# Channel-paired spatial attention, signed 1, 3 and 5 convolutions, gated sum

A Trainium2 kernel in Tile, and a series of changes to it. Each change is traced through the code, then its result is given.

Two images of 64 channels share the 128 partitions, and each pair's 4096 positions are handled as 8 blocks of 512 queries against 32 key tiles of 128. For each step TensorE writes scores into a two-bank PSUM tile of `ps_s`, ScalarE takes exponentials into tag "e" of `ep`, TensorE accumulates the weighted values in the two `acc` banks, and most of the exponentials are added into `self.es`. Small products such as mean scores, early columns and unary sums pass through tag "m" of `ps_m`, which has two slots, and the convolutions and the gate of finished blocks are placed between attention steps by `plan`. The first pair has a special start that computes two score tiles before its mean is subtracted. Dependencies between tiles are turned into semaphores by the framework, the main part stands under `tc.manual_schedule()`, and a counted range check selects a fallback that subtracts maxima.

## The inputs

The reference program's inputs, by name, type and shape:

~~~text
x: float32 [8, 64, 64, 64]
L0_conv_wq: float32 [64, 64]
L0_conv_bq: float32 [64]
L0_conv_wk: float32 [64, 64]
L0_conv_bk: float32 [64]
L0_conv_wv: float32 [64, 64]
L0_conv_bv: float32 [64]
L1_conv_move1: float32 [1, 64, 1, 1]
L1_conv_w1: float32 [64, 64, 1, 1]
L1_conv_cb1: float32 [64]
L1_conv_gamma1: float32 [64]
L1_conv_beta1: float32 [64]
L1_conv_rm1: float32 [64]
L1_conv_rv1: float32 [64]
L1_conv_move3: float32 [1, 64, 1, 1]
L1_conv_w3: float32 [64, 64, 3, 3]
L1_conv_cb3: float32 [64]
L1_conv_gamma3: float32 [64]
L1_conv_beta3: float32 [64]
L1_conv_rm3: float32 [64]
L1_conv_rv3: float32 [64]
L1_conv_move5: float32 [1, 64, 1, 1]
L1_conv_w5: float32 [64, 64, 5, 5]
L1_conv_cb5: float32 [64]
L1_conv_gamma5: float32 [64]
L1_conv_beta5: float32 [64]
L1_conv_rm5: float32 [64]
L1_conv_rv5: float32 [64]
L1_conv_gw: float32 [64, 16]
L1_conv_gb: float32 [64]
~~~

## The kernel

This version passes the check below. Parts that the changes do not touch are left out, as marked.

~~~python
from contextlib import ExitStack
import concourse.bass as bass
import concourse.tile as tile
from concourse import mybir
from concourse._compat import with_exitstack
from concourse.masks import make_identity
F32 = mybir.dt.float32
BF16 = mybir.dt.bfloat16
I32 = mybir.dt.int32
AF = mybir.ActivationFunctionType
ALU = mybir.AluOpType
AX = mybir.AxisListType
PSUM = bass.MemoryType.PSUM
P = 128
C = 64
HH = 64
N = HH * HH
KS = (1, 3, 5)
QB = 512
NQ = N // QB
NK = N // P
ROWS = QB // HH
SPLIT = [slice(0, 224), slice(224, QB)]
H = C
BN_EPS = 1e-5
TAPS = [[(r, c) for r in range(k) for c in range(k)] for k in KS]
FIRST = [0, 1, 10, 35]
DRAM_TILES = (5, 11, 17, 23)
PARTS = ((slice(0, 384), 1), (slice(384, QB), 4))
LOW, HIGH = 1e-20, 1e20
@with_exitstack
def conv_seq_kernel(ctx, tc, x, wqv, wk, wv, w1, w3, w5, wtap, gw, out):
# ... lines 33 to 37 left out
    cp = ctx.enter_context(tc.tile_pool(name="const", bufs=1))
    xp = ctx.enter_context(tc.tile_pool(name="xp", bufs=2))
    bp = ctx.enter_context(tc.tile_pool(name="blocks", bufs=10))
    ep = ctx.enter_context(tc.tile_pool(name="ep", bufs=5))
    fp = ctx.enter_context(tc.tile_pool(name="fp", bufs=1))
    sm = ctx.enter_context(tc.tile_pool(name="small", bufs=2))
    dp = ctx.enter_context(tc.tile_pool(name="dram", bufs=2, space=bass.MemoryType.DRAM))
    ps_s = ctx.enter_context(tc.tile_pool(name="ps_s", bufs=2, space=PSUM))
    ps_a = ctx.enter_context(tc.tile_pool(name="ps_a", bufs=1, space=PSUM))
    ps_m = ctx.enter_context(tc.tile_pool(name="ps_m", bufs=2, space=PSUM))
    def m_tile(name):
        return ps_m.tile([P, QB], F32, tag="m", name=name)
    def x_tile(name):
        return xp.tile([P, N], F32, tag="x", name=f"x_{name}")
# ... lines 52 to 57 left out
    wqv_s = cp.tile([P, P + 21], F32, tag="wqv", name="wqv_s")
    wq_s, vec = wqv_s[:, 0:P], wqv_s[:, P:]
    wk_s = cp.tile([P, P], F32, tag="wk", name="wk_s")
    wv_s = cp.tile([P, P], F32, tag="wv", name="wv_s")
    gw_s = cp.tile([P, P], F32, tag="gw", name="gw_s")
    w_all = xp.tile([P, 35 * C], F32, tag="x", name="w_all")
    w_tap = xp.tile([P, FIRST[3], C], F32, tag="v", name="w_tap")
# ... lines 65 to 82 left out
    ones = cp.tile([P, P], F32, tag="ones", name="ones")
    nc.vector.memset(ones, 1.0)
    ident = cp.tile([P, P], F32, tag="ident", name="ident")
    make_identity(nc, ident)
    wu = cp.tile([P, P], F32, tag="wu", name="wu")
    nc.gpsimd.memset(wu, 0.0)
    rec = cp.tile([P, 8], F32, tag="rec", name="rec")
    fit = cp.tile([P, 2, n_pairs * (NQ + 1) + 1], F32, tag="fit", name="fit")
    lim = cp.tile([P, 3], F32, tag="lim", name="lim")
    nc.vector.memset(lim[:, 0:1], -LOW)
    nc.vector.memset(lim[:, 1:2], HIGH)
    wt = cp.tile([P, FIRST[3], C], BF16, tag="wt", name="wt")
    wc = {
        k: cp.tile([P, k + 3, k * C], BF16, tag=f"wc{k}", name=f"wc{k}") for k in KS[1:]
# ... lines 97 to 99 left out
    sy = [[]] + [
        [
            cp.tile([P, HH + k - 1, HH + k - 1], BF16, tag=f"s{k}", name=f"s{k}")
# ... lines 103 to 110 left out
    mm = cp.tile([P, P], F32, tag="mm", name="mm")
    kb = cp.tile([P, 1], F32, tag="kb", name="kb")
    bv2 = cp.tile([P, 1], F32, tag="bv2", name="bv2")
    ngb = cp.tile([P, 1], F32, tag="ngb", name="ngb")
    inv = cp.tile([P, 3], F32, tag="inv", name="inv")
    def warm(n):
        t = m_tile("warm")
        for _ in range(n):
            nc.tensor.matmul(t[:, 0:P], ones, ones, start=True, stop=True)
    def projection():
        t = m_tile("mm_p")
        nc.tensor.matmul(t[:, 0:P], wq_s, wk_s, start=True, stop=True)
        nc.vector.tensor_copy(mm, t[:, 0:P])
    def key_bias():
        t = m_tile("kb_p")
        nc.tensor.matmul(t[:, 0:1], wk_s, bq_s, start=True, stop=True)
        nc.vector.tensor_copy(kb, t[:, 0:1])
# ... lines 128 to 133 left out
    sf = cp.tile([P, 3], F32, tag="sf", name="sf")
    nm = cp.tile([P, 3], F32, tag="nm", name="nm")
    def weight_mean(n):
        one = slice(n, n + 1)
        nc.vector.tensor_reduce(nm[:, one], w_all[:, taps[n]], AX.X, ALU.add, negate=True)
        nc.vector.tensor_scalar(nm[:, one], nm[:, one], 1.0 / (C * KS[n] ** 2), None, ALU.mult)
# ... lines 140 to 145 left out
    scale = cp.tile([P, 3], F32, tag="scale", name="scale")
    frac = cp.tile([P, 3], F32, tag="frac", name="frac")
    sh3 = cp.tile([P, 3], F32, tag="sh3", name="sh3")
    shift = cp.tile([P, 1], F32, tag="shift", name="shift")
# ... lines 150 to 159 left out
    diag = cp.tile([C, 3, C], F32, tag="diag", name="diag")
    nmb = cp.tile([P, 3, C], F32, tag="nmb", name="nmb")
    def mean_rows():
        for n in range(3):
            nc.vector.tensor_scalar(diag[:, n, :], ident[0:C, 0:C], nm[0:C, n : n + 1], None, ALU.mult)
# ... lines 165 to 170 left out
    def centre(n):
        ws = w_tap[:, FIRST[n] : FIRST[n + 1], :]
        nc.vector.tensor_tensor(
            ws, ws, nmb[:, n : n + 1, :].broadcast_to([P, len(TAPS[n]), C]), ALU.add
        )
    def weight_signs(n):
        nc.scalar.activation(
            wt[:, FIRST[n] : FIRST[n + 1], :], w_tap[:, FIRST[n] : FIRST[n + 1], :], AF.Sign
        )
    def tap_row(k, r):
        at = FIRST[k // 2] + k * r
        return wt[:, at : at + k, :].rearrange("p k c -> p (k c)")
    def weight_combinations(k):
# ... lines 184 to 203 left out
        def ends():
            ts(e, g[0], 15.0 if k == 5 else 1.0, None, ALU.mult)
            ts(o, g[k - 1], -15.0 if k == 5 else 4.0, None, ALU.mult)
        steps = [ones_, lambda: twos(2, g)]
        if k == 5:
            steps.append(lambda: twos(4, g[::-1]))
        return steps + [ends]
    class Pair:
        def __init__(self, name, xt):
            self.name, self.x = name, xt
            self.xs = sm.tile([P, 8], F32, tag="xs", name=f"xs_{name}")
            self.q, self.x2, self.s, self.y1, self.acc, self.o = {}, {}, {}, {}, {}, {}
            self.sides = []
            self.es, self.r, self.joint, self.sc, self.gap, self.t = {}, {}, None, None, None, None
        def tile(self, pool, tag, i, shape=(P, QB), dtype=F32):
            return pool.tile(list(shape), dtype, tag=tag, name=f"{tag}_{self.name}_{i}")
        def mean_part(self, c, cols, scalar=False):
            if scalar:
                junk = sm.tile([P, N // 4], BF16, tag="cl", name=f"mean_{self.name}_{c}")
                nc.scalar.activation(
                    junk[:, 0 : cols.stop - cols.start],
                    self.x[:, cols],
                    AF.Identity,
                    accum_out=self.xs[:, c : c + 1],
                )
            else:
                nc.vector.tensor_reduce(self.xs[:, c : c + 1], self.x[:, cols], AX.X, ALU.add)
        def mean_sum(self, parts=4):
            self.xm = self.tile(sm, "xm", 0, (P, 1))
            nc.vector.tensor_reduce(self.xm, self.xs[:, 0:parts], AX.X, ALU.add)
        def mean_scores(self):
            self.pm = m_tile(f"pm_{self.name}")
            for b in range(2):
                nc.tensor.matmul(
                    self.pm[img[b], 0:1], mm[img[b], img[b]], self.xm[img[b]], start=True, stop=True
                )
        def mean_scores_out(self):
            self.mx = self.tile(sm, "mx", 0, (P, 1))
            nc.vector.tensor_scalar(self.mx, self.pm[:, 0:1], 1.0 / N, None, ALU.mult)
            self.nmx = self.tile(sm, "nmx", 0, (P, 1))
            nc.vector.tensor_scalar(self.nmx, self.pm[:, 0:1], -1.0 / N, None, ALU.mult)
        def value_tiles(self):
            self.v = self.tile(xp, "v", 0, (P, NK, P))
            wx = self.wx = self.tile(sm, "wx", 0, (P, C + 2))
            for b in range(2):
                nc.vector.tensor_copy(wx[img[b], 0:C], wv_s[img[b], img[b]])
        def value_weights(self, tiles=True):
            if tiles:
                self.value_tiles()
            nc.vector.tensor_tensor(self.wx[:, C : C + 1], self.mx, kb, ALU.add)
        def early_queries(self, qb):
            q = self.q[qb] = self.tile(sm, "q", qb)
            nc.vector.tensor_copy(q[img[0]], self.pq[0][img[0]])
            nc.scalar.copy(q[img[1]], self.pq[1][img[1]])
        def early_values(self):
            pv = self.pv = acc_banks(f"pv_{self.name}_e")
            for i in range(4):
                for h in range(2):
                    for b in range(2):
                        nc.tensor.matmul(
                            pv[b][img[h], i * C : (i + 1) * C],
                            self.x[img[b], bass.ds(i * P + h * H, H)],
                            self.wx[img[b], 0:C],
                            start=True,
                            stop=True,
                        )
        def early_values_out(self):
            for b in range(2):
                nc.scalar.copy(
                    self.v[:, 0:4, img[b]], self.pv[b][:, 0 : 4 * C].rearrange("p (t c) -> p t c", c=C)
                )
        def early_columns(self):
            nc.vector.tensor_scalar(self.wx[:, C + 1 : C + 2], self.nmx, 1.0 / 8.0, None, ALU.mult)
            pb = misc_banks(f"pb_{self.name}_e")
            for i in range(4):
                for h in range(2):
                    for b in range(2):
                        nc.tensor.matmul(
                            pb[b][img[h], 2 * i : 2 * i + 2],
                            self.x[img[b], bass.ds(i * P + h * H, H)],
                            self.wx[img[b], C : C + 2],
                            start=True,
                            stop=True,
                        )
            self.add = self.tile(sm, "add", 0, (P, 2, 4, 2))
            for b in range(2):
                nc.vector.tensor_copy(
                    self.add[:, b], pb[b][:, 0:8].rearrange("p (t c) -> p t c", c=2)
                )
        def early_exponentials(self, ps, j):
            e = ep.tile([P, 2, QB], F32, tag="e", name=f"e_{self.name}_e{j}")
            for b in range(2):
                nc.scalar.activation(
                    e[:, b, :], ps[:, b, :], AF.Exp, scale=1.0 / 8.0, bias=self.add[:, b, j, 1:2]
                )
            return e
        def early_unary(self):
            self.eu = self.tile(sm, "eu", 0, (P, 2, NK))
            nc.scalar.activation(self.eu[:, :, 0:4], self.add[:, :, :, 0], AF.Exp)
        def mean_to_queries(self, qb):
            q = self.q[qb]
            nc.vector.tensor_scalar(q, q, self.mx, None, ALU.subtract)
        def values(self, g, unary=True):
            pv = ps_s.tile([P, 2, QB], F32, tag="s", name=f"pv_{self.name}_{g}")
            w = C + 1
            for i in range(4):
                for h in range(2):
                    for b in range(2):
                        nc.tensor.matmul(
                            pv[img[h], b, i * w : (i + 1) * w],
                            self.x[img[b], bass.ds((4 * g + i) * P + h * H, H)],
                            self.wx[img[b], 0:w],
                            start=True,
                            stop=True,
# ... lines 318 to 323 left out
            if unary:
                if g == 0:
                    self.eu = self.tile(sm, "eu", 0, (P, 2, NK))
                nc.scalar.activation(
                    self.eu[:, :, 4 * g : 4 * g + 4], pvv[:, :, :, C], AF.Exp
                )
        def unary_part(self, g):
            t = self.tile(sm, "cl", g)
            tv = t.rearrange("p (t b c) -> p b t c", b=2, c=C)
            nc.vector.tensor_tensor(
                tv,
                self.v[:, 4 * g : 4 * g + 4, :].rearrange("p t (b c) -> p b t c", b=2),
                self.eu[:, :, 4 * g : 4 * g + 4].unsqueeze(3).broadcast_to([P, 2, 4, C]),
                ALU.mult,
            )
            if g == 0:
                self.vu = t
            else:
                if g == 1:
                    old, self.vu = self.vu, self.tile(fp, "vu", 0)
                else:
                    old = self.vu
                nc.vector.tensor_tensor(self.vu, old, t, ALU.add)
        def unary_sum(self):
            for w in (2 * P, P):
                nc.vector.tensor_tensor(
                    self.vu[:, 0:w], self.vu[:, 0:w], self.vu[:, w : 2 * w], ALU.add
                )
            su = self.tile(sm, "su2", 0, (P, 2))
            nc.vector.tensor_reduce(su, self.eu, AX.X, ALU.add)
            self.eub = self.tile(sm, "cl", "s")[:, 0:P]
            for b in range(2):
                nc.vector.tensor_scalar(self.eub[:, img[b]], ones[:, 0:C], su[:, b : b + 1], None, ALU.mult)
        def unary_end(self):
            po = self.po = m_tile(f"po_{self.name}")
            nc.tensor.matmul(po[:, 0:1], self.vu[:, 0:P], ones[:, 0:1], start=True, stop=True)
            nc.tensor.matmul(po[:, 1:2], self.eub, ones[:, 0:1], start=True, stop=True)
        def unary_out(self):
            su = self.tile(sm, "su", 0, (P, 1))
            nc.vector.reciprocal(su, self.po[:, 1:2])
            self.check(su, n_pairs * NQ + int(self.name))
            self.ou = self.tile(sm, "ou", 0, (P, 1))
            nc.vector.scalar_tensor_tensor(self.ou, self.po[:, 0:1], su, bv2, ALU.mult, ALU.add)
        def shifted_unary(self):
            u = self.tile(sm, "u", 0, (P, 1))
            nc.vector.tensor_tensor(u, self.mx, kb, ALU.add)
            for b in range(2):
                nc.vector.tensor_scalar(wu[img[b], img[b]], ones[img[b], 0:C], u[img[b]], None, ALU.mult)
            us = self.tile(sm, "us", 0, (P, NQ))
            ux = self.tile(sm, "ux", 0, (P, NQ))
            um = self.tile(sm, "um", 0, (P, NQ))
            def logits(nb, again):
                pu = m_tile(f"pu_{self.name}_{nb}_{again}")
                nc.tensor.matmul(pu, wu, self.x[:, bass.ts(nb, QB)], start=True, stop=True)
                return pu
            for nb in range(NQ):
                nc.vector.tensor_reduce(um[:, nb : nb + 1], logits(nb, 0), AX.X, ALU.max)
            top = self.tile(sm, "top", 0, (P, 1))
            nc.vector.tensor_reduce(top, um, AX.X, ALU.max, negate=True)
            for nb in range(NQ):
                one = slice(nb, nb + 1)
                eu = self.tile(sm, "cl", f"e{nb}")
                nc.scalar.activation(eu, logits(nb, 1), AF.Exp, bias=top, accum_out=us[:, one])
                nc.vector.scalar_tensor_tensor(
                    eu, eu, 1.0, self.x[:, bass.ts(nb, QB)], ALU.mult, ALU.mult, accum_out=ux[:, one]
                )
            su = self.tile(sm, "su", 1, (P, 1))
            xu = self.tile(sm, "xu", 0, (P, 1))
            nc.vector.tensor_reduce(su, us, AX.X, ALU.add)
            nc.vector.tensor_reduce(xu, ux, AX.X, ALU.add)
            nc.vector.reciprocal(su, su)
            nc.vector.tensor_tensor(xu, xu, su, ALU.mult)
            po = m_tile(f"pw_{self.name}")
            nc.tensor.matmul(po[:, 0:1], wv_s, xu, start=True, stop=True)
            self.ou = self.tile(sm, "ou", 0, (P, 1))
            nc.vector.tensor_tensor(self.ou, po[:, 0:1], bv2, ALU.add)
        def check(self, r, i, sides=(0, 1)):
            w = r.shape[-1]
            for side in sides:
                if w <= 8:
                    junk = self.tile(sm, "ck", f"{i}_{side}", (P, 8), BF16)
                else:
                    junk = self.tile(fp, "rc", f"ck_{i}_{side}", dtype=BF16)
                nc.scalar.activation(
                    junk[:, 0:w],
                    r,
                    AF.Sign,
                    bias=lim[:, side : side + 1],
                    scale=1.0 - 2.0 * side,
                    accum_out=fit[:, side, i : i + 1],
                )
        def query_tiles(self, qb, two=None):
            self.pq = (two or misc_banks)(f"pq_{self.name}_{qb}")
# ... lines 417 to 424 left out
        def queries_out(self, qb):
            q = self.q[qb] = self.tile(sm, "q", qb)
            nc.vector.tensor_scalar(q[img[0]], self.pq[0][img[0]], self.mx[img[0]], None, ALU.subtract)
            nc.scalar.activation(q[img[1]], self.pq[1][img[1]], AF.Identity, bias=self.nmx[img[1]])
        def copy_x(self, qb, row):
            self.xc = self.tile(fp, "xc", qb, (P, SPLIT[1].stop - SPLIT[1].start))
# ... lines 431 to 443 left out
        def split_queries_out(self, qb):
            q = self.q[qb] = self.tile(sm, "q", qb)
# ... lines 446 to 448 left out
        def scores(self, qb, j, neg=None, part=(slice(0, QB), 1), exp=True):
# ... lines 450 to 452 left out
            ps = ps_s.tile([P, 2, QB], F32, tag="s", name=f"ps_{name}")
            for i in range(n):
                for h in range(2):
                    for b in range(2):
                        nc.tensor.matmul(
                            ps[img[h], b, i * w : (i + 1) * w],
                            self.x[img[b], bass.ds((n * j + i) * P + h * H, H)],
                            self.q[qb][img[b], cols],
                            start=True,
# ... lines 462 to 465 left out
            if neg is not None:
                for b in range(2):
                    nc.tensor.matmul(ps[:, b, :], ones[img[b], :], neg[img[b], :], start=False, stop=True)
            e = ep.tile([P, 2, QB], F32, tag="e", name=f"e_{name}")[:, :, 0 : n * w]
            nc.scalar.activation(e, ps[:, :, 0 : n * w], AF.Exp, scale=1.0 / 8.0)
            return e
        def weighted(self, qb, j, e, part=(slice(0, QB), 1)):
            cols, n = part
            w = cols.stop - cols.start
            if j == 0:
                self.acc[qb] = acc_banks(f"acc_{self.name}_{qb}_{cols.start}")
            for t in range(n * j, n * j + n):
                at = (t - n * j) * w
                for b in range(2):
                    for h in range(2):
                        nc.tensor.matmul(
                            self.acc[qb][h][img[b], 0:w],
                            self.v[img[h], t, img[b]],
                            e[img[h], b, at : at + w],
                            start=(t == 0),
                            stop=(t == NK - 1),
                        )
        def summed(self, qb, j, e, dram=False):
            if dram and j in DRAM_TILES:
                self.add_in_dram(qb, e, j == DRAM_TILES[0])
            elif j == 0:
                self.first = e
            elif j == 1:
                self.es[qb] = self.tile(sm, "es", qb, (P, 2, QB))[:, :, 0 : e.shape[-1]]
                nc.vector.tensor_tensor(self.es[qb], self.first, e, ALU.add)
            else:
                nc.vector.tensor_tensor(self.es[qb], self.es[qb], e, ALU.add)
        def weighted_out(self, qb, cols=slice(0, QB)):
            acc, w = self.acc.pop(qb), cols.stop - cols.start
            if cols.start == 0:
                self.o[qb] = [self.tile(fp, f"o{h}", qb) for h in range(2)]
            nc.scalar.copy(self.o[qb][0][:, cols], acc[0][:, 0:w])
            nc.vector.tensor_copy(self.o[qb][1][:, cols], acc[1][:, 0:w])
        def add_in_dram(self, qb, e, first=False):
            if first:
                self.sent = self.tile(dp, "es", qb, (4, 32, 4, QB // 2))
            out = self.sent.rearrange("g i q c -> (g i) (q c)")
            e = e.rearrange("p b c -> p (b c)")
            if first:
                nc.gpsimd.dma_start(out=out, in_=e)
            else:
                nc.gpsimd.dma_start(out=out, in_=e, accum_op=ALU.add)
        def send(self, qb):
            self.add_in_dram(qb, self.es.pop(qb))
        def gather(self, qb):
            self.parts = self.tile(ep, "e", f"parts_{qb}", (P, 4, QB // 2))
# ... lines 517 to 521 left out
        def fold_first(self, qb):
            two = [self.parts[:, 2 * i : 2 * i + 2, :] for i in range(2)]
            nc.vector.tensor_tensor(two[0], two[0], two[1], ALU.add)
            self.rc = self.tile(fp, "rc", qb, (P, QB // 2))
        def fold(self, qb):
            parts, f, t = self.parts, self.rc, self.parts[:, 0, :]
            nc.vector.tensor_tensor(f, parts[:, 0, :], parts[:, 1, :], ALU.add)
            nc.vector.transpose(out=t, in_=f)
        def fold_last(self, qb):
            t = self.parts[:, 0, :]
            nc.vector.tensor_reduce(
                rec, t.rearrange("p (k i) -> p k i", i=32), AX.X, ALU.add
            )
            nc.vector.reciprocal(rec, rec)
            nc.vector.transpose(out=self.rc, in_=rec.unsqueeze(2).broadcast_to([P, 8, 32]))
        def spread(self, qb):
            rows = self.tile(dp, "rc", qb, (4, QB // 2))
            nc.sync.dma_start(out=rows, in_=self.rc[0:P:32, :])
            self.r[qb] = self.tile(fp, "r", qb)
# ... lines 541 to 560 left out
        def reciprocals_wide(self, qb, cols):
            if cols.start == 0:
                self.r[qb] = self.tile(fp, "r", qb)
# ... lines 564 to 567 left out
        def added(self, qb, cols=slice(0, QB)):
            if cols.start == 0:
                self.x2[qb] = self.tile(bp, "x2", qb)
            o = self.o[qb]
            nc.vector.tensor_tensor(self.x2[qb][:, cols], o[0][:, cols], o[1][:, cols], ALU.add)
# ... lines 573 to 578 left out
        def check_block(self, qb, side):
            self.check(rec, int(self.name) * NQ + qb, (side,))
        def join_blocks(self):
            y = [self.tile(sm, "cl", f"j{p}", (P, 2 * QB), BF16) for p in (P, C)]
            self.joint = y, self.tile(sm, "es", "j", (P, 2 * QB))
# ... lines 584 to 587 left out
        def signs(self, qb, r0=0, r1=ROWS, copy=nc.sync.dma_start):
            if qb not in self.y1:
                self.y1[qb] = [
                    sm.tile([p, QB], BF16, tag=f"y{p}", bufs=4, name=f"y{p}_{self.name}_{qb}")
# ... lines 592 to 607 left out
        def copy_tile(self):
            self.sc = self.tile(xp, "v", "sc", (P, W5, W5), BF16)
            self.sc3 = self.tile(xp, "x", "sc3", (C, W3, W3), BF16)
# ... lines 611 to 623 left out
            def pairs(rows, r):
                at = min(r, 2)
                fours = rows[:, r - at : r - at + 8, :].rearrange("p (q f) w -> p q (f w)", f=4)
                return fours[:, :, at * w : (at + 2) * w]
            def one(i, r):
                return f[:, i, :, r * w : r * w + w]
            def ends(f):
                return t[:, 2 * k + 2 : 2 * k + 6, :].rearrange("p (q f) w -> p q (f w)", f=2)
# ... lines 632 to 640 left out
                def differences():
                    tt(d, y[:, 0:10, :], y[:, 2:12, :], ALU.subtract)
                    nc.vector.tensor_scalar(d4, d, 4.0, None, ALU.mult)
                def first():
                    tt(f[:, 0], pairs(d, 1), pairs(d4, 3), ALU.subtract)
                    tt(f[:, 1], pairs(d4, 1), pairs(d, 3), ALU.subtract)
                    tt(f[:, 2], pairs(d4, 1), pairs(d4, 3), ALU.subtract)
                def second():
                    stt(f[:, 2], pairs(y, 3), -9.0, f[:, 2], ALU.mult, ALU.add)
                    tt(f[:, 3], pairs(d4, 0), pairs(d4, 4), ALU.add)
                def third():
                    stt(ends(f), pairs(d, 2), -17.0, f[:, 3], ALU.mult, ALU.add)
                    plus_minus(0, one(2, 1), None, one(2, 0))
# ... lines 654 to 660 left out
            def differences():
                tt(d[:, 0:8, :], y[:, 0:8, :], y[:, 2:10, :], ALU.subtract)
                stt(f[:, 0], pairs(y, 1), -4.0, pairs(y, 3), ALU.mult, ALU.add)
                plus_minus(0, one(0, 1), None, one(0, 0))
# ... lines 665 to 672 left out
        def rows5(self, qb):
            y = sy[2][0][:, qb * ROWS : qb * ROWS + 12, :]
            d = [self.tile(fp, f"o{i}", f"d{qb}", (P, 10, W5), BF16) for i in range(2)]
            f = self.tile(fp, "r", f"f{qb}", (P, 4, 2, 2 * W5), BF16)
            self.t5 = self.tile(fp, "t5", qb, (P, 16, W5), BF16)
            self.steps5 = self.combine(5, y, d, f, self.t5)
        def rows3(self, qb):
            y = sy[1][0][:, qb * ROWS : qb * ROWS + 10, :]
            rows = self.tile(fp, "o0", f"d3_{qb}", (P, 14, W3), BF16)
            f = rows[:, 10:14, :].rearrange("p (q f) w -> p q (f w)", q=2).unsqueeze(1)
            d, self.t3 = rows[:, 0:10, :], self.tile(fp, "t3", qb, (P, 12, W3), BF16)
            self.steps3 = self.combine(3, y, d, f, self.t3)
        def row_step(self, qb, k, i):
            if i == 0:
                (self.rows5 if k == 5 else self.rows3)(qb)
            (self.steps5 if k == 5 else self.steps3)[i]()
        def row_copies(self, k):
            if k == 5:
                ec = self.tile(fp, "ec", 0, (P, 4 * W5 + 12 * W3), BF16)
# ... lines 692 to 718 left out
        def sum_tile(self, qb):
            return bp.tile([P, QB], F32, tag="sb", bufs=9, name=f"sb_{self.name}_{qb}")
        def gap_column(self):
            if self.gap is None:
                self.gap, self.n_gaps = self.tile(sm, "gap", 0, (P, 2 * NQ)), 0
            self.n_gaps += 1
            return self.gap[:, self.n_gaps - 1 : self.n_gaps]
        def begin_rows(self, qb):
            self.s[qb] = self.sum_tile(qb)
            nc.scalar.activation(self.s[qb], self.z1, AF.Identity, bias=shift, scale=scale[:, 0:1])
        def hold(self, z, i, n, by, vector=False):
            if self.t is None:
                tile_ = self.tile(fp, "pt", 0, (P, 14, 2 * HH))
# ... lines 732 to 738 left out
        def join(self, z, i, n):
            out = self.t[:, i : i + n, :].rearrange("p n w -> p (n w)")
            nc.vector.scalar_tensor_tensor(out, z, frac[:, 1:2], out, ALU.mult, ALU.add)
# ... lines 742 to 747 left out
        def odd_powers(self):
            for n, by in ((1, 2.0), (2, 0.5)):
                d = self.pairs[:, n, :, 1, :]
                nc.scalar.activation(d, d, AF.Identity, scale=by)
# ... lines 752 to 766 left out
        def rows(self, qb):
            return qb * ROWS, ROWS, self.y1[qb]
        def joint_rows(self, r0, r1):
            y = [t[:, r0 * HH : r1 * HH] for t in self.joint[0]]
            return N // HH - 2 * ROWS + r0, r1 - r0, y
# ... lines 772 to 786 left out
        def convs_out(self, rows, z, n, late=False):
# ... lines 788 to 800 left out
            for h in range(len(z[n])):
                gap = dict(accum_out=self.gap_column()) if n == 2 and (late or h == 1) else {}
                if late and (n, h) == (2, 0):
                    side = self.tile(fp, ("vu", "xc")[len(self.sides)], "late", (P, w))
# ... lines 805 to 812 left out
        def sides_in(self):
            for s, side in self.sides:
                nc.gpsimd.tensor_tensor(s, s, side, ALU.add)
        def gate_mean(self):
            self.ga = self.tile(sm, "ga", 0, (P, 1))
            self.n_mean = self.n_gaps
            nc.vector.tensor_reduce(self.ga, self.gap[:, 0 : self.n_gaps], AX.X, ALU.add)
# ... lines 820 to 831 left out
        def gate(self):
            self.gate_logits()
            self.gate_out()
        def gate_out(self):
            self.gt = self.tile(sm, "gt", 0, (P, 1))
# ... lines 837 to 839 left out
        def store(self, qb, rows, parts=1):
            s, x2, w = self.s.pop(qb), self.x2.pop(qb), QB // parts
            for i in range(parts):
                c = bass.ts(i, w)
                nc.vector.scalar_tensor_tensor(s[:, c], s[:, c], self.gt, x2[:, c], ALU.mult, ALU.add)
                nc.sync.dma_start(out=of[rows, qb * QB + i * w : qb * QB + (i + 1) * w], in_=s[:, c])
    def mix(q, c, one=None, two=None, late=False, then=()):
        seqs = {}
        for b in range(2):
            own, copy = [], []
            if q is not None:
                own += ["q", None, None, None]
            if c is not None:
                t1, t3, t5 = [[(n, i) for i in range(KS[n] ** 2)] for n in range(3)]
                half0, half1 = (own, copy) if b == 0 else (copy, own)
                n0 = (35 + len(own)) // 2 - 10 - len(half0)
                early = max(7 - len(half0), 0) if q is not None else 0
                early = min(early, n0)
                half0 += t5[0:early] + t3[0:3] + t1 + t3[3:] + t5[early:n0]
                half1 += t5[n0:]
            seqs[b, b], seqs[b, 1 - b] = own, copy
        if c is not None:
            p, rows = c
            z, name = {}, f"{p.name}_{rows[0]}"
        if q is not None:
            q[0].query_tiles(q[1])
        last = {}
        for key, seq in seqs.items():
            for at, t in enumerate(seq):
                if t not in ("q", None):
                    last[key, t[0]] = at
        begun = set()
        for at in range(max(len(seq) for seq in seqs.values())):
            for (b, h), seq in sorted(seqs.items(), key=lambda item: (item[0][0] != item[0][1], item[0])):
                t = seq[at] if at < len(seq) else None
                if t is None:
                    continue
                if t == "q":
                    q[0].queries(q[1], b)
                    continue
                n, i = t
                if n not in z:
                    z[n] = (one_bank, one, two)[n](f"z{n}_{name}")[0 : max(n, 1)]
                p.conv_tap(rows, z, b, h, n, i, (b, h, n) not in begun, at == last[(b, h), n])
                begun.add((b, h, n))
            if q is not None and at == 3:
                q[0].queries_out(q[1])
            for n in range(2):
                if c is not None and at == max(last[(b, 0), n] for b in range(2)):
                    p.convs_out(rows, z, n)
        for f, *a in then:
            f(*a)
        if c is not None:
            p.convs_out(rows, z, 2, late)
# ... lines 894 to 901 left out
            def products(k, *names):
                return [((k, n), i, 0.25) for n in names for i in range(k)]
# ... lines 904 to 954 left out
    def one_bank(name):
        return [m_tile(name)]
    def banks(pool, tag):
        def two(name):
            t = pool.tile([P, 2, QB], F32, tag=tag, name=name)
            return [t[:, 0, :], t[:, 1, :]]
        return two
    quarters = [slice(c * N // 4, (c + 1) * N // 4) for c in range(4)]
    score_banks = banks(ps_s, "s")
    def score_tiles(name):
        return [ps_s.tile([P, 2, QB], F32, tag="s", name=f"{name}_{h}")[:, 0, :] for h in range(2)]
    def acc_banks(name):
        return [ps_a.tile([P, QB], F32, tag=f"acc{h}", name=f"{name}_{h}") for h in range(2)]
    def misc_banks(name):
        return [m_tile(f"{name}_{h}") for h in range(2)]
    def rows_of(pr):
        return slice(pr * P, (pr + 1) * P)
    def attend(pairs, early):
        pending = None
        n_blocks = n_pairs * NQ
        def block(g):
            return pairs[g // NQ], g % NQ
        def rows(g):
            return pairs[g // NQ], pairs[g // NQ].rows(g % NQ)
        def plan(g):
            at = {}
            def put(i, f, *a):
                at.setdefault(i, []).append((f, a))
            pr, qb = divmod(g, NQ)
            def nx():
                return pairs[pr + 1]
            if g >= 1:
# ... lines 987 to 990 left out
            def both():
                q = block(g + 1) if g + 1 < n_blocks else None
                mix_rows(q, rows(g - 3) if g >= 3 else None)
            if g >= 1:
                put(0, both)
            if qb == 4 and pr + 1 < n_pairs:
                put(1, lambda: nx().mean_scores())
                put(1, lambda: nx().mean_scores_out())
                put(2, lambda: nx().value_weights())
            if qb == 0 and pr >= 1 or g == 1:
                put(1 if pr else 3, pairs[g // NQ].unary_end)
                put(1 if pr else 3, pairs[g // NQ].unary_out)
            if g == 1:
                put(5, mean_rows_out)
# ... lines 1005 to 1013 left out
            if g >= 1:
# ... lines 1015 to 1019 left out
                put(11, p.check_block, b, 1)
                at0 = 13 if g < n_blocks - 1 else 11
                put(at0, p.added, b)
                put(at0 + 2, p.finish, b)
                put(at0 + (3 if g < n_blocks - 1 else 4), p.signs_wide, b, 2)
                put(at0 + (5 if g < n_blocks - 1 else 6), p.signs_wide, b, 1)
                put(at0 + 7, p.signs, b)
            if g + 2 < n_blocks:
                put(2, lambda: block(g + 2)[0].copy_x(block(g + 2)[1], (g + 2) // NQ * P))
            if 2 <= g < n_blocks - 1:
                p2, b2 = block(g - 2)
                for i in range(5):
# ... lines 1032 to 1062 left out
            if pr + 1 < n_pairs:
                if qb == 2:
                    def begin():
                        pairs[pr + 1] = Pair(str(pr + 1), x_tile(str(pr + 1)))
                    def load(cols):
                        nc.sync.dma_start(out=nx().x[:, cols], in_=xf[rows_of(pr + 1), cols])
# ... lines 1069 to 1076 left out
                if qb >= 4:
# ... lines 1078 to 1081 left out
                    if qb == NQ - 1:
                        put(28, lambda: nx().unary_sum())
            if g == n_blocks - 1:
                put(1, pairs[-1].join_blocks)
            return at
        def plan_last():
            at, (first, _) = {}, PARTS
            for i, steps in plan(n_blocks - 1).items():
                at[i * QB // first[0].stop] = steps
            def put(i, f, *a):
                at.setdefault(i, []).append((f, a))
            p, b = pairs[-1], NQ - 1
            cols = first[0]
            r1 = cols.stop // HH
            put(NK - 5, lambda: mix(None, rows(n_blocks - 3), one_bank, score_banks))
            put(NK - 2, lambda: mix(None, (p, p.joint_rows(0, 6)), one_bank, score_banks))
            put(NK, p.weighted_out, b, cols)
            put(NK + 1, p.added, b, cols)
            put(NK + 1, p.sums_wide, b, first)
            put(NK + 1, p.reciprocals_wide, b, cols)
            put(NK + 2, p.finish, b, cols)
            put(NK + 3, lambda: p.check(p.r[b][:, cols], n_blocks - 1))
            put(NK + 4, p.signs_wide, b, 2, 0, r1)
            put(NK + 5, p.signs_wide, b, 1, 0, r1)
            put(NK + 6, p.signs, b, 0, r1)
            return at
        for g in range(n_blocks):
            pr, qb = divmod(g, NQ)
            last = g == n_blocks - 1
            at = plan_last() if last else plan(g)
            p = pairs[pr]
            parts = PARTS if last else ((slice(0, QB), 1),)
            steps = [(part, j) for part in parts for j in range(NK // part[1])]
            for i, (part, j) in enumerate(steps):
                first = g == 0 and j < len(early)
                e = early[j] if first else p.scores(qb, j, None, part)
                new = (p, (qb, j, e), part)
                if pending is not None:
                    pending[0].weighted(*pending[1], pending[2])
                    pending[0].summed(*pending[1], g < n_blocks - 1)
                for f, a in at.pop(i, ()):
                    f(*a)
                pending = new
            assert not at, at.keys()
        pending[0].weighted(*pending[1], pending[2])
        pending[0].summed(*pending[1])
        p, b = pairs[-1], NQ - 1
        part = PARTS[1]
        cols = part[0]
        r0, r1 = cols.start // HH, ROWS
# ... lines 1132 to 1137 left out
        for n in (2, 1):
            p.signs_wide(b, n, r0, r1, None)
            p.copy_signs(b, n, r0, r1, (nc.vector.tensor_copy, nc.gpsimd.tensor_copy))
        p.signs(b, r0, r1, nc.gpsimd.tensor_copy)
        def acc_bank(h):
            return lambda name: [ps_a.tile([P, QB], F32, tag=f"acc{h}", name=name)]
        def count(side):
            p.check(p.r[b][:, cols], n_pairs * (NQ + 1), (side,))
# ... lines 1146 to 1149 left out
        nb_ = sm.tile([P, 1], F32, tag="nb", name="nb")
        nc.vector.tensor_reduce(nb_, fit, AX.XY, ALU.add)
        nc.vector.tensor_scalar(nb_, nb_, n_pairs * (16.0 * NQ + 2.0) - 16.0 + 2 * QB, None, ALU.is_equal)
        pre = acc_banks("pre")
        for i in range(2):
            nc.tensor.matmul(pre[i], ident, p.x2[i], start=True, stop=False)
        p.gate_out()
        p.sides_in()
        diag_g = sm.tile([P, P], F32, tag="diag_g", bufs=1, name="diag_g")
        nc.scalar.activation(diag_g, ident, AF.Identity, scale=p.gt)
        rows_p = rows_of(n_pairs - 1)
        pb = m_tile("pb")
        nc.tensor.matmul(pb[:, 0:1], ones, nb_, start=True, stop=True)
        for i in range(2):
            nc.tensor.matmul(pre[i], diag_g, p.s[i], start=False, stop=True)
            nc.scalar.copy(p.s[i], pre[i])
            nc.scalar.dma_start(out=of[rows_p, bass.ts(i, QB)], in_=p.s[i])
        p.store(2, rows_p, parts=2)
        good = sm.tile([P, 1], I32, tag="good", name="good")
        nc.vector.tensor_copy(good, pb[:, 0:1])
        for i in range(3, NQ):
            p.store(i, rows_p)
        return good
    with tc.manual_schedule():
# ... lines 1174 to 1183 left out
        first.early_queries(0)
        early = [first.scores(0, j, exp=False) for j in range(2)]
        first.mean_part(1, quarters[1], True)
        first.mean_part(2, quarters[2])
# ... lines 1188 to 1195 left out
        warm(3)
        first.early_values_out()
        first.value_weights(False)
        first.early_columns()
        early = [first.early_exponentials(ps, j) for j, ps in enumerate(early)]
        first.early_unary()
        first.mean_to_queries(0)
        mix((first, 1), None)
        good = attend([first] + [None] * (n_pairs - 1), early)
    n_good = nc.values_load(good[0:1, 0:1])
    with tc.If(n_good < P):
        neg = fp.tile([P, QB], F32, tag="t5", name="neg")
        nc.vector.memset(neg, 0.0)
        with tc.For_i(0, n_pairs * P, P) as row:
            rows = bass.ds(row, P)
            p = Pair("g", load_x("g", rows))
            for c in range(4):
                p.mean_part(c, quarters[c])
            p.mean_sum()
            p.mean_scores()
            p.mean_scores_out()
            p.value_weights()
            p.shifted_unary()
            for g in range(NQ):
                p.values(g, unary=False)
            for qb in range(NQ):
                mix((p, qb), None)
                for h in range(QB // P):
                    part = sm.tile([P, 2, NQ], F32, tag="part", name=f"part_{qb}_{h}")
                    for kb_ in range(NQ):
                        ps = ps_s.tile([P, 2, QB], F32, tag="s", name=f"px_{qb}_{h}_{kb_}")
                        for b in range(2):
                            nc.tensor.matmul(
                                ps[:, b, :],
                                p.q[qb][img[b], bass.ts(h, P)],
                                p.x[img[b], bass.ts(kb_, QB)],
                                start=True,
                                stop=True,
                            )
                        nc.vector.tensor_reduce(part[:, :, kb_], ps, AX.X, ALU.max)
                    nm = sm.tile([P, 2], F32, tag="nmx", name=f"nmx_{qb}_{h}")
                    nc.vector.tensor_reduce(nm, part, AX.X, ALU.max, negate=True)
                    pn = m_tile(f"pn_{qb}_{h}")
                    for b in range(2):
                        nc.tensor.matmul(
                            pn[C * b : C * b + 1, 0:P], nm[:, b : b + 1], ident, start=True, stop=True
                        )
                        nc.vector.tensor_copy(
                            neg[C * b : C * b + 1, bass.ts(h, P)], pn[C * b : C * b + 1, 0:P]
                        )
                for j in range(NK):
                    e = p.scores(qb, j, neg)
                    p.weighted(qb, j, e)
                    p.summed(qb, j, e)
                p.weighted_out(qb)
                p.sums_wide(qb)
# ... lines 1252 to 1265 left out
def kernel(**inputs):
# ... lines 1267 to 1275 left out
    def conv(name):
        return np.asarray(inputs["L1_conv_" + name])
# ... lines 1278 to 1305 left out
    args = [
        nc.dram_tensor(n, a.shape, mybir.dt.from_np(a.dtype), kind="ExternalInput").ap()
        for n, a in arrays.items()
    ]
    res = nc.dram_tensor("out", arrays["in_x"].shape, F32, kind="ExternalOutput").ap()
# ... lines 1311 to 1315 left out
~~~

## The check

Each version is built for the chip and then run in the instruction-level simulator with its race detector on. The run must end, and the outputs must be finite and agree with the reference within bounds. A version can fail by a data race (a PSUM bank conflict among them), a semaphore race, a deadlock, NaN or inf, wrong values, a read of memory that it has not written, or a refusal by the build. The simulator fills memory that was never written with NaN and refuses most reads of bytes that still belong to an earlier tile. Tile gives a tile its slot at its first write; tiles of one tag take their slots in the order in which the code first writes them, while other ready work may be reordered; a deadlock over slots is found when the kernel is built.

## Change 1, to the kernel above

This one passes the check and is taken as given; some later changes start from it.

~~~diff
--- before.py
+++ after.py
@@ -250,6 +250,10 @@
         def value_weights(self, tiles=True):
             if tiles:
                 self.value_tiles()
+            else:
+                nc.vector.tensor_scalar(
+                    self.wx[:, C + 1 : C + 2], self.pm[:, 0:1], -1.0 / (8 * N), None, ALU.mult
+                )
             nc.vector.tensor_tensor(self.wx[:, C : C + 1], self.mx, kb, ALU.add)
         def early_queries(self, qb):
             q = self.q[qb] = self.tile(sm, "q", qb)
~~~

## Change 2, on top of change 1

~~~diff
--- before.py
+++ after.py
@@ -240,6 +240,7 @@
         def mean_scores_out(self):
             self.mx = self.tile(sm, "mx", 0, (P, 1))
             nc.vector.tensor_scalar(self.mx, self.pm[:, 0:1], 1.0 / N, None, ALU.mult)
+        def minus_mean_scores(self):
             self.nmx = self.tile(sm, "nmx", 0, (P, 1))
             nc.vector.tensor_scalar(self.nmx, self.pm[:, 0:1], -1.0 / N, None, ALU.mult)
         def value_tiles(self):
@@ -276,23 +277,23 @@
                 nc.scalar.copy(
                     self.v[:, 0:4, img[b]], self.pv[b][:, 0 : 4 * C].rearrange("p (t c) -> p t c", c=C)
                 )
-        def early_columns(self):
-            nc.vector.tensor_scalar(self.wx[:, C + 1 : C + 2], self.nmx, 1.0 / 8.0, None, ALU.mult)
-            pb = misc_banks(f"pb_{self.name}_e")
-            for i in range(4):
+        def early_columns(self, i0):
+            if i0 == 0:
+                self.add = self.tile(sm, "add", 0, (P, 2, 4, 2))
+            pb = misc_banks(f"pb_{self.name}_e{i0}")
+            for i in range(2):
                 for h in range(2):
                     for b in range(2):
                         nc.tensor.matmul(
                             pb[b][img[h], 2 * i : 2 * i + 2],
-                            self.x[img[b], bass.ds(i * P + h * H, H)],
+                            self.x[img[b], bass.ds((i0 + i) * P + h * H, H)],
                             self.wx[img[b], C : C + 2],
                             start=True,
                             stop=True,
                         )
-            self.add = self.tile(sm, "add", 0, (P, 2, 4, 2))
             for b in range(2):
                 nc.vector.tensor_copy(
-                    self.add[:, b], pb[b][:, 0:8].rearrange("p (t c) -> p t c", c=2)
+                    self.add[:, b, i0 : i0 + 2], pb[b][:, 0:4].rearrange("p (t c) -> p t c", c=2)
                 )
         def early_exponentials(self, ps, j):
             e = ep.tile([P, 2, QB], F32, tag="e", name=f"e_{self.name}_e{j}")
@@ -353,21 +354,21 @@
                 nc.vector.tensor_tensor(
                     self.vu[:, 0:w], self.vu[:, 0:w], self.vu[:, w : 2 * w], ALU.add
                 )
-            su = self.tile(sm, "su2", 0, (P, 2))
-            nc.vector.tensor_reduce(su, self.eu, AX.X, ALU.add)
-            self.eub = self.tile(sm, "cl", "s")[:, 0:P]
+            nc.vector.tensor_reduce(self.vu[:, P : P + 2], self.eu, AX.X, ALU.add)
+        def unary_end(self):
+            self.po = m_tile(f"po_{self.name}")
+            nc.tensor.matmul(self.po[:, 0 : P + 2], ones, self.vu[:, 0 : P + 2], start=True, stop=True)
+        def unary_out(self):
+            po = self.po
+            su, raw = (self.tile(sm, n, 0, (P, 1)) for n in ("su", "raw"))
             for b in range(2):
-                nc.vector.tensor_scalar(self.eub[:, img[b]], ones[:, 0:C], su[:, b : b + 1], None, ALU.mult)
-        def unary_end(self):
-            po = self.po = m_tile(f"po_{self.name}")
-            nc.tensor.matmul(po[:, 0:1], self.vu[:, 0:P], ones[:, 0:1], start=True, stop=True)
-            nc.tensor.matmul(po[:, 1:2], self.eub, ones[:, 0:1], start=True, stop=True)
-        def unary_out(self):
-            su = self.tile(sm, "su", 0, (P, 1))
-            nc.vector.reciprocal(su, self.po[:, 1:2])
+                nc.vector.reciprocal(su[img[b]], po[img[b], P + b : P + b + 1])
             self.check(su, n_pairs * NQ + int(self.name))
+            nc.vector.scalar_tensor_tensor(
+                self.tile(sm, "cl", "o")[:, 0:P], po[:, 0:P], 1.0, ident, ALU.mult, ALU.mult, accum_out=raw
+            )
             self.ou = self.tile(sm, "ou", 0, (P, 1))
-            nc.vector.scalar_tensor_tensor(self.ou, self.po[:, 0:1], su, bv2, ALU.mult, ALU.add)
+            nc.vector.scalar_tensor_tensor(self.ou, raw, su, bv2, ALU.mult, ALU.add)
         def shifted_unary(self):
             u = self.tile(sm, "u", 0, (P, 1))
             nc.vector.tensor_tensor(u, self.mx, kb, ALU.add)
@@ -1000,6 +1001,7 @@
             if qb == 4 and pr + 1 < n_pairs:
                 put(1, lambda: nx().mean_scores())
                 put(1, lambda: nx().mean_scores_out())
+                put(1, lambda: nx().minus_mean_scores())
                 put(2, lambda: nx().value_weights())
             if qb == 0 and pr >= 1 or g == 1:
                 put(1 if pr else 3, pairs[g // NQ].unary_end)
@@ -1154,6 +1156,8 @@
         nb_ = sm.tile([P, 1], F32, tag="nb", name="nb")
         nc.vector.tensor_reduce(nb_, fit, AX.XY, ALU.add)
         nc.vector.tensor_scalar(nb_, nb_, n_pairs * (16.0 * NQ + 2.0) - 16.0 + 2 * QB, None, ALU.is_equal)
+        pb = m_tile("pb")
+        nc.tensor.matmul(pb[:, 0:1], ones, nb_, start=True, stop=True)
         pre = acc_banks("pre")
         for i in range(2):
             nc.tensor.matmul(pre[i], ident, p.x2[i], start=True, stop=False)
@@ -1162,8 +1166,6 @@
         diag_g = sm.tile([P, P], F32, tag="diag_g", bufs=1, name="diag_g")
         nc.scalar.activation(diag_g, ident, AF.Identity, scale=p.gt)
         rows_p = rows_of(n_pairs - 1)
-        pb = m_tile("pb")
-        nc.tensor.matmul(pb[:, 0:1], ones, nb_, start=True, stop=True)
         for i in range(2):
             nc.tensor.matmul(pre[i], diag_g, p.s[i], start=False, stop=True)
             nc.scalar.copy(p.s[i], pre[i])
@@ -1200,10 +1202,12 @@
         warm(3)
         first.early_values_out()
         first.value_weights(False)
-        first.early_columns()
+        first.early_columns(0)
         early = [first.early_exponentials(ps, j) for j, ps in enumerate(early)]
+        first.minus_mean_scores()
+        first.mean_to_queries(0)
+        first.early_columns(2)
         first.early_unary()
-        first.mean_to_queries(0)
         mix((first, 1), None)
         good = attend([first] + [None] * (n_pairs - 1), early)
     n_good = nc.values_load(good[0:1, 0:1])
@@ -1218,6 +1222,7 @@
             p.mean_sum()
             p.mean_scores()
             p.mean_scores_out()
+            p.minus_mean_scores()
             p.value_weights()
             p.shifted_unary()
             for g in range(NQ):
~~~

The change splits early_columns into two halves, computes self.nmx in minus_mean_scores after the early exponentials, rebuilds the unary sums on one ones matmul, and allocates pb earlier. Two things are to be checked: whether raw and su receive each channel's sum and its own image's normaliser from po, and whether tag "m" has slots for both banks of early_columns(0) given where self.pm is last read.

`unary_sum` folds `self.vu` from 512 columns to 128, then stores the two images' sums of `self.eu` in columns 128 and 129. The `ones` matmul gives each row of `po` the partition sums of these 130 columns. Multiplying by `ident` with `accum_out=raw` leaves row p with column p, its channel's sum, and `su[img[b]]` inverts column `P + b`, its own image's. Both arrive correctly.

Tag "m" has 2 slots. `self.pm` keeps one until its last reader, now the `tensor_scalar` of `minus_mean_scores`, called after `early_columns(0)`. There the first matmul gives `pb[0]` the other slot, and the next one, b = 1, needs a slot for `pb[1]`.

Under `tc.manual_schedule()`, as the name says, each engine keeps the code's order, and the Trainium skill's PSUM page makes VectorE's queue strict FIFO. The two `tensor_copy` reads of `pb` stand ahead of that `tensor_scalar`. So `pb[1]` waits for `self.pm`'s slot, the slot for the `tensor_scalar`, that for the copies, and the copies for `pb[1]`'s matmuls. The circle is closed with 2 of 2 slots held.

Verdict: it deadlocks.

Result: the version deadlocked.

~~~text
DeadlockException: Deadlock detected!
Tile pb_0_e0_1_239 (needed by I-241, InstMatmult from kernel.py::287) is waiting for a slot of tag 'm' of pool 'ps_m' (bufs=2); all of that tag's slots are held by pb_0_e0_0_238, pm_0_224.
If the tiles on a line above must be live at the same time, raise bufs= for their tag or give some of them another tag.
  line 1320, in kernel: with tile.TileContext(nc) as tc:
~~~

## Change 3, on top of change 1

~~~diff
--- before.py
+++ after.py
@@ -240,6 +240,7 @@
         def mean_scores_out(self):
             self.mx = self.tile(sm, "mx", 0, (P, 1))
             nc.vector.tensor_scalar(self.mx, self.pm[:, 0:1], 1.0 / N, None, ALU.mult)
+        def minus_mean_scores(self):
             self.nmx = self.tile(sm, "nmx", 0, (P, 1))
             nc.vector.tensor_scalar(self.nmx, self.pm[:, 0:1], -1.0 / N, None, ALU.mult)
         def value_tiles(self):
@@ -276,23 +277,23 @@
                 nc.scalar.copy(
                     self.v[:, 0:4, img[b]], self.pv[b][:, 0 : 4 * C].rearrange("p (t c) -> p t c", c=C)
                 )
-        def early_columns(self):
-            nc.vector.tensor_scalar(self.wx[:, C + 1 : C + 2], self.nmx, 1.0 / 8.0, None, ALU.mult)
-            pb = misc_banks(f"pb_{self.name}_e")
-            for i in range(4):
+        def early_columns(self, i0):
+            if i0 == 0:
+                self.add = self.tile(sm, "add", 0, (P, 2, 4, 2))
+            pb = misc_banks(f"pb_{self.name}_e{i0}")
+            for i in range(2):
                 for h in range(2):
                     for b in range(2):
                         nc.tensor.matmul(
                             pb[b][img[h], 2 * i : 2 * i + 2],
-                            self.x[img[b], bass.ds(i * P + h * H, H)],
+                            self.x[img[b], bass.ds((i0 + i) * P + h * H, H)],
                             self.wx[img[b], C : C + 2],
                             start=True,
                             stop=True,
                         )
-            self.add = self.tile(sm, "add", 0, (P, 2, 4, 2))
             for b in range(2):
                 nc.vector.tensor_copy(
-                    self.add[:, b], pb[b][:, 0:8].rearrange("p (t c) -> p t c", c=2)
+                    self.add[:, b, i0 : i0 + 2], pb[b][:, 0:4].rearrange("p (t c) -> p t c", c=2)
                 )
         def early_exponentials(self, ps, j):
             e = ep.tile([P, 2, QB], F32, tag="e", name=f"e_{self.name}_e{j}")
@@ -353,21 +354,21 @@
                 nc.vector.tensor_tensor(
                     self.vu[:, 0:w], self.vu[:, 0:w], self.vu[:, w : 2 * w], ALU.add
                 )
-            su = self.tile(sm, "su2", 0, (P, 2))
-            nc.vector.tensor_reduce(su, self.eu, AX.X, ALU.add)
-            self.eub = self.tile(sm, "cl", "s")[:, 0:P]
+            nc.vector.tensor_reduce(self.vu[:, P : P + 2], self.eu, AX.X, ALU.add)
+        def unary_end(self):
+            self.po = m_tile(f"po_{self.name}")
+            nc.tensor.matmul(self.po[:, 0 : P + 2], ones, self.vu[:, 0 : P + 2], start=True, stop=True)
+        def unary_out(self):
+            po = self.po
+            su, raw = (self.tile(sm, n, 0, (P, 1)) for n in ("su", "raw"))
             for b in range(2):
-                nc.vector.tensor_scalar(self.eub[:, img[b]], ones[:, 0:C], su[:, b : b + 1], None, ALU.mult)
-        def unary_end(self):
-            po = self.po = m_tile(f"po_{self.name}")
-            nc.tensor.matmul(po[:, 0:1], self.vu[:, 0:P], ones[:, 0:1], start=True, stop=True)
-            nc.tensor.matmul(po[:, 1:2], self.eub, ones[:, 0:1], start=True, stop=True)
-        def unary_out(self):
-            su = self.tile(sm, "su", 0, (P, 1))
-            nc.vector.reciprocal(su, self.po[:, 1:2])
+                nc.vector.reciprocal(su[img[b]], po[img[b], P + b : P + b + 1])
             self.check(su, n_pairs * NQ + int(self.name))
+            nc.vector.scalar_tensor_tensor(
+                self.tile(sm, "cl", "o")[:, 0:P], po[:, 0:P], 1.0, ident, ALU.mult, ALU.mult, accum_out=raw
+            )
             self.ou = self.tile(sm, "ou", 0, (P, 1))
-            nc.vector.scalar_tensor_tensor(self.ou, self.po[:, 0:1], su, bv2, ALU.mult, ALU.add)
+            nc.vector.scalar_tensor_tensor(self.ou, raw, su, bv2, ALU.mult, ALU.add)
         def shifted_unary(self):
             u = self.tile(sm, "u", 0, (P, 1))
             nc.vector.tensor_tensor(u, self.mx, kb, ALU.add)
@@ -1000,6 +1001,7 @@
             if qb == 4 and pr + 1 < n_pairs:
                 put(1, lambda: nx().mean_scores())
                 put(1, lambda: nx().mean_scores_out())
+                put(1, lambda: nx().minus_mean_scores())
                 put(2, lambda: nx().value_weights())
             if qb == 0 and pr >= 1 or g == 1:
                 put(1 if pr else 3, pairs[g // NQ].unary_end)
@@ -1154,6 +1156,8 @@
         nb_ = sm.tile([P, 1], F32, tag="nb", name="nb")
         nc.vector.tensor_reduce(nb_, fit, AX.XY, ALU.add)
         nc.vector.tensor_scalar(nb_, nb_, n_pairs * (16.0 * NQ + 2.0) - 16.0 + 2 * QB, None, ALU.is_equal)
+        pb = m_tile("pb")
+        nc.tensor.matmul(pb[:, 0:1], ones, nb_, start=True, stop=True)
         pre = acc_banks("pre")
         for i in range(2):
             nc.tensor.matmul(pre[i], ident, p.x2[i], start=True, stop=False)
@@ -1162,8 +1166,6 @@
         diag_g = sm.tile([P, P], F32, tag="diag_g", bufs=1, name="diag_g")
         nc.scalar.activation(diag_g, ident, AF.Identity, scale=p.gt)
         rows_p = rows_of(n_pairs - 1)
-        pb = m_tile("pb")
-        nc.tensor.matmul(pb[:, 0:1], ones, nb_, start=True, stop=True)
         for i in range(2):
             nc.tensor.matmul(pre[i], diag_g, p.s[i], start=False, stop=True)
             nc.scalar.copy(p.s[i], pre[i])
@@ -1200,10 +1202,12 @@
         warm(3)
         first.early_values_out()
         first.value_weights(False)
-        first.early_columns()
+        first.minus_mean_scores()
+        first.early_columns(0)
         early = [first.early_exponentials(ps, j) for j, ps in enumerate(early)]
+        first.mean_to_queries(0)
+        first.early_columns(2)
         first.early_unary()
-        first.mean_to_queries(0)
         mix((first, 1), None)
         good = attend([first] + [None] * (n_pairs - 1), early)
     n_good = nc.values_load(good[0:1, 0:1])
@@ -1218,6 +1222,7 @@
             p.mean_sum()
             p.mean_scores()
             p.mean_scores_out()
+            p.minus_mean_scores()
             p.value_weights()
             p.shifted_unary()
             for g in range(NQ):
~~~

The change splits early_columns into two halves, computes self.nmx in minus_mean_scores just before the first half, rebuilds the unary sums on one ones matmul, and allocates pb earlier. Two things are to be checked: whether tag "m" has slots for both banks of early_columns(0) given where self.pm is last read, and whether raw and su receive each channel's sum and its own image's normaliser from po.

Tag "m" has 2 slots, and `self.pm` holds one until its last reader, the `tensor_scalar` in `minus_mean_scores`. For the first pair that call stands before `early_columns(0)`, so on VectorE it is ahead of both copies of `pb`, and it reads only what `mean_scores`' matmuls wrote. The slot of `self.pm` and the one used by `warm(3)` therefore come free for the two banks. `early_columns(2)` takes two more tiles, whose slots free when the first half's copies end; those copies wait for no later tile. Each half writes columns 0 to 3 and copies `0:4`. Column `C + 1` of `self.wx`, read by these matmuls, is written in `value_weights(False)`.

`unary_sum` folds `self.vu` to 128 columns and puts the images' sums of `self.eu` in columns 128 and 129. The `ones` matmul repeats the partition sums of all 130 columns on every row of `po`. The product with `ident`, accumulated along the row, leaves channel p's sum in row p of `raw`. `su[img[b]]` inverts column `P + b`, so each half gets its own image's normaliser.

Verdict: it passes the check.

Result: the version passed the check.

## Change 4, on top of change 1

~~~diff
--- before.py
+++ after.py
@@ -240,6 +240,7 @@
         def mean_scores_out(self):
             self.mx = self.tile(sm, "mx", 0, (P, 1))
             nc.vector.tensor_scalar(self.mx, self.pm[:, 0:1], 1.0 / N, None, ALU.mult)
+        def minus_mean_scores(self):
             self.nmx = self.tile(sm, "nmx", 0, (P, 1))
             nc.vector.tensor_scalar(self.nmx, self.pm[:, 0:1], -1.0 / N, None, ALU.mult)
         def value_tiles(self):
@@ -276,15 +277,16 @@
                 nc.scalar.copy(
                     self.v[:, 0:4, img[b]], self.pv[b][:, 0 : 4 * C].rearrange("p (t c) -> p t c", c=C)
                 )
-        def early_columns(self):
-            nc.vector.tensor_scalar(self.wx[:, C + 1 : C + 2], self.nmx, 1.0 / 8.0, None, ALU.mult)
-            pb = misc_banks(f"pb_{self.name}_e")
-            for i in range(4):
+        def early_columns(self, i0):
+            if i0 == 0:
+                self.add = self.tile(sm, "add", 0, (P, 2, 4, 2))
+            pb = misc_banks(f"pb_{self.name}_e{i0}")
+            for i in range(2):
                 for h in range(2):
                     for b in range(2):
                         nc.tensor.matmul(
                             pb[b][img[h], 2 * i : 2 * i + 2],
-                            self.x[img[b], bass.ds(i * P + h * H, H)],
+                            self.x[img[b], bass.ds((i0 + i) * P + h * H, H)],
                             self.wx[img[b], C : C + 2],
                             start=True,
                             stop=True,
@@ -489,14 +491,14 @@
                             start=(t == 0),
                             stop=(t == NK - 1),
                         )
-        def summed(self, qb, j, e, dram=False):
+        def summed(self, qb, j, e, dram=False, begin=nc.vector):
             if dram and j in DRAM_TILES:
                 self.add_in_dram(qb, e, j == DRAM_TILES[0])
             elif j == 0:
                 self.first = e
             elif j == 1:
                 self.es[qb] = self.tile(sm, "es", qb, (P, 2, QB))[:, :, 0 : e.shape[-1]]
-                nc.vector.tensor_tensor(self.es[qb], self.first, e, ALU.add)
+                begin.tensor_tensor(self.es[qb], self.first, e, ALU.add)
             else:
                 nc.vector.tensor_tensor(self.es[qb], self.es[qb], e, ALU.add)
         def weighted_out(self, qb, cols=slice(0, QB)):
@@ -1000,6 +1002,7 @@
             if qb == 4 and pr + 1 < n_pairs:
                 put(1, lambda: nx().mean_scores())
                 put(1, lambda: nx().mean_scores_out())
+                put(1, lambda: nx().minus_mean_scores())
                 put(2, lambda: nx().value_weights())
             if qb == 0 and pr >= 1 or g == 1:
                 put(1 if pr else 3, pairs[g // NQ].unary_end)
@@ -1122,7 +1125,8 @@
                 new = (p, (qb, j, e), part)
                 if pending is not None:
                     pending[0].weighted(*pending[1], pending[2])
-                    pending[0].summed(*pending[1], g < n_blocks - 1)
+                    begin = nc.gpsimd if pending[2] == PARTS[1] else nc.vector
+                    pending[0].summed(*pending[1], g < n_blocks - 1, begin)
                 for f, a in at.pop(i, ()):
                     f(*a)
                 pending = new
@@ -1154,6 +1158,8 @@
         nb_ = sm.tile([P, 1], F32, tag="nb", name="nb")
         nc.vector.tensor_reduce(nb_, fit, AX.XY, ALU.add)
         nc.vector.tensor_scalar(nb_, nb_, n_pairs * (16.0 * NQ + 2.0) - 16.0 + 2 * QB, None, ALU.is_equal)
+        pb = m_tile("pb")
+        nc.tensor.matmul(pb[:, 0:1], ones, nb_, start=True, stop=True)
         pre = acc_banks("pre")
         for i in range(2):
             nc.tensor.matmul(pre[i], ident, p.x2[i], start=True, stop=False)
@@ -1162,8 +1168,6 @@
         diag_g = sm.tile([P, P], F32, tag="diag_g", bufs=1, name="diag_g")
         nc.scalar.activation(diag_g, ident, AF.Identity, scale=p.gt)
         rows_p = rows_of(n_pairs - 1)
-        pb = m_tile("pb")
-        nc.tensor.matmul(pb[:, 0:1], ones, nb_, start=True, stop=True)
         for i in range(2):
             nc.tensor.matmul(pre[i], diag_g, p.s[i], start=False, stop=True)
             nc.scalar.copy(p.s[i], pre[i])
@@ -1200,10 +1204,12 @@
         warm(3)
         first.early_values_out()
         first.value_weights(False)
-        first.early_columns()
+        first.minus_mean_scores()
+        first.early_columns(0)
         early = [first.early_exponentials(ps, j) for j, ps in enumerate(early)]
+        first.mean_to_queries(0)
+        first.early_columns(2)
         first.early_unary()
-        first.mean_to_queries(0)
         mix((first, 1), None)
         good = attend([first] + [None] * (n_pairs - 1), early)
     n_good = nc.values_load(good[0:1, 0:1])
@@ -1218,6 +1224,7 @@
             p.mean_sum()
             p.mean_scores()
             p.mean_scores_out()
+            p.minus_mean_scores()
             p.value_weights()
             p.shifted_unary()
             for g in range(NQ):
~~~

The change calls early_columns twice, two tiles per call, moves self.nmx into minus_mean_scores, allocates pb earlier, and starts the last part's self.es sum on nc.gpsimd. Two things are to be checked: whether the gpsimd addition is ordered before the vector additions into self.es[qb], and whether the columns each early_columns call copies into self.add are written by its matmuls and kept for their readers.

`begin` is `nc.gpsimd` only where `pending[2] == PARTS[1]`, and `summed` uses it only at `j == 1`. That addition reads `self.first` and `e` and makes the first write of `self.es[qb]`, all in SBUF. The vector addition at j = 2 reads and rewrites the same tile, a tracked read after write, so it waits for the gpsimd addition. This place holds.

`early_columns(0)` now runs `for i in range(2)`, and its matmuls write `2 * i : 2 * i + 2`, columns 0 to 3 of each `pb[b]`. The unchanged `tensor_copy` still reads `pb[b][:, 0:8]`. Columns 4 to 7 are written by nothing in this tile. The banks of tag "m" also serve `m_tile("warm")`, whose matmuls write `t[:, 0:P]`, 128 columns, so those bytes still belong to an earlier tile. The copy for b = 0 is the first to read them and is refused.

A second fault follows: `early_columns(2)` makes a new `self.add` and fills all of `self.add[:, b]`, putting tiles 2 and 3 where `early_unary` expects 0 and 1. It comes later, since the call with 0 runs first.

Verdict: it reads memory that it has not written, or goes out of bounds.

Result: the version read memory that it had not written, or went out of bounds.

~~~text
RuntimeError: Attempt to read data for psum tensor pb_0_e0_0_240 (id: 13) accessed memory that's potentially conflicting with
  - warm_141 (line 49, id: 1)
~~~

## Change 5, on top of change 3

~~~diff
--- before.py
+++ after.py
@@ -490,14 +490,14 @@
                             start=(t == 0),
                             stop=(t == NK - 1),
                         )
-        def summed(self, qb, j, e, dram=False):
+        def summed(self, qb, j, e, dram=False, begin=nc.vector):
             if dram and j in DRAM_TILES:
                 self.add_in_dram(qb, e, j == DRAM_TILES[0])
             elif j == 0:
                 self.first = e
             elif j == 1:
                 self.es[qb] = self.tile(sm, "es", qb, (P, 2, QB))[:, :, 0 : e.shape[-1]]
-                nc.vector.tensor_tensor(self.es[qb], self.first, e, ALU.add)
+                begin.tensor_tensor(self.es[qb], self.first, e, ALU.add)
             else:
                 nc.vector.tensor_tensor(self.es[qb], self.es[qb], e, ALU.add)
         def weighted_out(self, qb, cols=slice(0, QB)):
@@ -1124,7 +1124,8 @@
                 new = (p, (qb, j, e), part)
                 if pending is not None:
                     pending[0].weighted(*pending[1], pending[2])
-                    pending[0].summed(*pending[1], g < n_blocks - 1)
+                    begin = nc.gpsimd if pending[2] == PARTS[1] else nc.vector
+                    pending[0].summed(*pending[1], g < n_blocks - 1, begin)
                 for f, a in at.pop(i, ()):
                     f(*a)
                 pending = new
@@ -1202,9 +1203,9 @@
         warm(3)
         first.early_values_out()
         first.value_weights(False)
-        first.minus_mean_scores()
         first.early_columns(0)
         early = [first.early_exponentials(ps, j) for j, ps in enumerate(early)]
+        first.minus_mean_scores()
         first.mean_to_queries(0)
         first.early_columns(2)
         first.early_unary()
~~~

The change starts the self.es sum of the last part on nc.gpsimd and moves minus_mean_scores from before early_columns(0) to after the early exponentials. Two things are to be checked: whether tag "m" has slots for both banks of early_columns(0) given where self.pm is last read, and whether the gpsimd addition is ordered after the exponentials it reads and before the vector additions into self.es[qb].

Tag "m" has `bufs=2`. `self.pm` occupies one slot until all its readers are done, and the last is the `tensor_scalar` making `self.nmx`, which now stands after `early_columns(0)` and the exponentials. In `early_columns(0)` the loop over b is innermost: the first matmul writes `pb[0]` and takes the slot that `warm(3)` used, and the second writes `pb[1]` and finds none free.

`minus_mean_scores` cannot come earlier to free one. Under `tc.manual_schedule()`, as the name says, the code's order holds on each engine, and the Trainium skill's PSUM page calls VectorE's queue strict FIFO. Both `tensor_copy` reads of `pb` precede the `tensor_scalar`, and the one for b = 1 needs `pb[1]` written. Matmul waits for slot, slot for `tensor_scalar`, `tensor_scalar` for copies, copies for matmul: the build finds a deadlock.

The other place is sound. At `j == 1` of `PARTS[1]` the gpsimd addition reads two tiles that ScalarE's activations wrote, and the vector addition at j = 2 reads the `self.es[qb]` it writes. Both are tracked as read after write.

Verdict: it deadlocks.

Result: the version deadlocked.

~~~text
DeadlockException: Deadlock detected!
Tile pb_0_e0_1_239 (needed by I-241, InstMatmult from kernel.py::287) is waiting for a slot of tag 'm' of pool 'ps_m' (bufs=2); all of that tag's slots are held by pb_0_e0_0_238, pm_0_224.
If the tiles on a line above must be live at the same time, raise bufs= for their tag or give some of them another tag.
  line 1321, in kernel: with tile.TileContext(nc) as tc:
~~~

## Change 6, on top of change 3

~~~diff
--- before.py
+++ after.py
@@ -490,14 +490,14 @@
                             start=(t == 0),
                             stop=(t == NK - 1),
                         )
-        def summed(self, qb, j, e, dram=False):
+        def summed(self, qb, j, e, dram=False, begin=nc.vector):
             if dram and j in DRAM_TILES:
                 self.add_in_dram(qb, e, j == DRAM_TILES[0])
             elif j == 0:
                 self.first = e
             elif j == 1:
                 self.es[qb] = self.tile(sm, "es", qb, (P, 2, QB))[:, :, 0 : e.shape[-1]]
-                nc.vector.tensor_tensor(self.es[qb], self.first, e, ALU.add)
+                begin.tensor_tensor(self.es[qb], self.first, e, ALU.add)
             else:
                 nc.vector.tensor_tensor(self.es[qb], self.es[qb], e, ALU.add)
         def weighted_out(self, qb, cols=slice(0, QB)):
@@ -1124,7 +1124,8 @@
                 new = (p, (qb, j, e), part)
                 if pending is not None:
                     pending[0].weighted(*pending[1], pending[2])
-                    pending[0].summed(*pending[1], g < n_blocks - 1)
+                    begin = nc.gpsimd if pending[2] == PARTS[1] else nc.vector
+                    pending[0].summed(*pending[1], g < n_blocks - 1, begin)
                 for f, a in at.pop(i, ()):
                     f(*a)
                 pending = new
~~~

The change gives summed a parameter begin and passes nc.gpsimd for blocks of PARTS[1], so that the first addition into self.es[qb] for that part runs there. Two things are to be checked: whether the comparison pending[2] == PARTS[1] selects only the steps of the last part, and whether self.first and e stay in their slots until the gpsimd addition, with later vector additions waiting on it.

`parts` is `PARTS` only when `last` is true; every other block uses `(slice(0, QB), 1)`. `PARTS[1]` is `(slice(384, QB), 4)`, which equals neither that pair nor `PARTS[0]`. The test reads `pending[2]`, the part stored with the pending step, so a step of `PARTS[0]` finished during the first step of `PARTS[1]` still compares unequal. The second part has 32 / 4 = 8 steps, and `begin` is used only at `j == 1`, so exactly one addition moves. The call after the loop and the fallback's call keep `nc.vector`.

`self.first` and `e` are tag "e" tiles of `ep`, with 5 slots, and a slot is freed only after all its tile's accessors, now including the gpsimd addition. When j = 1 is summed, `scores` has been called for j = 2, so this part has three such tiles. Of these the addition reads only the first two, and it asks for its "es" slot at the same place as before, so no later tile holds it up. All operands are in SBUF, which GpSimd reaches. The vector addition at j = 2 reads `self.es[qb]`, a tracked read after write, and waits for it.

Verdict: it passes the check.

Result: the version passed the check.
